# A change to a kernel

A Trainium2 kernel in raw Bass. Each change is traced through the code before it is run; then its result is given, and at the end why.

## The inputs

From the reference program:

~~~python
kernel_name = 'mk_adaln_d1_jaxref_r4_bd4b18'
~~~

The reference program's inputs, by name, type and shape:

~~~text
L0_attn_x: float32 [8, 1024, 256]
L0_attn_A: float32 [256, 256]
L0_attn_B: float32 [256, 256]
L0_attn_C: float32 [256, 256]
L0_attn_gamma: float32 [256]
L0_attn_beta: float32 [256]
L0_ffn_wf: float32 [256, 256]
L0_ffn_uf: float32 [256, 256]
L0_ffn_bf: float32 [256]
L0_ffn_wi: float32 [256, 256]
L0_ffn_ui: float32 [256, 256]
L0_ffn_bi: float32 [256]
L0_ffn_wc: float32 [256, 256]
L0_ffn_uc: float32 [256, 256]
L0_ffn_bc: float32 [256]
L0_ffn_wo: float32 [256, 256]
L0_ffn_uo: float32 [256, 256]
L0_ffn_bo: float32 [256]
L0_ffn_in_c: float32 [256]
L0_c: float32 [8, 256]
L0_wmod: float32 [256, 1536]
~~~

## The kernel

This version passes the check below. Parts that the changes do not touch are left out, as marked.

~~~python
import concourse.bass as bass
from concourse import mybir
from contextlib import ExitStack
class At:
    def __init__(self, i, c):
        self.i, self.c = i, c
    def lin(self, k, c0=0):
        c = k * self.c + c0
        return c if isinstance(self.i, int) else self.i * (2 * k) + c
    def half(self, k, back, c0=0):
        c = k * ((self.c - back) // 2) + c0
        return c if isinstance(self.i, int) else self.i * k + c
def adaln_kernel(nc, x, A, B, C, gamma, beta, wf, uf, bf, wi, ui, bi, wc, uc, bc, wo, uo, bo, in_c, cond, wmod, out):
    f32 = mybir.dt.float32
    f32r = mybir.dt.float32r
    i32 = mybir.dt.int32
    ALU = mybir.AluOpType
    ACT = mybir.ActivationFunctionType
    AX = mybir.AxisListType
    P = 128
    NB, S, D = x.shape
    K = P // NB
    L = S // K
    H = D // P
    SKIP = 8
    PAIRS = L // 2
    SP0 = SKIP // 2
    RP1 = PAIRS - SP0
    W = 2 * D
    GROUP = 8
    NG = PAIRS // GROUP
    GC = 2 * GROUP * K
    RING = 2 * GROUP
    EPS = 1e-5
    TOL = 2.0 ** -18
# ... lines 36 to 38 left out
    TAIL = G0 + PAIRS
    CS = G0 - 1
    R1LAG = 6
    UNITS1 = PAIRS + 4
    RAW = 8
    LATE = ["wf", "wi", "wc", "uf", "ui", "uc", "wo", "uo"]
    LOADS = {1: ["B", "A", "wmod", "C"], 2: ["affine"], 3: ["wf"], 4: ["wi"], 5: ["wc"], 6: ["bias"]}
# ... lines 46 to 48 left out
    h_park = nc.dram_tensor("h_park", [PAIRS, P, W], f32, kind="Internal").ap()
    ctx = ExitStack()
    with ctx:
        def sb(name, shape, dt=f32):
            return ctx.enter_context(nc.sbuf_tensor(name, shape, dt))
        def sem(name):
            return ctx.enter_context(nc.semaphore(name))
# ... lines 56 to 59 left out
        AT = sb("AT", [P, H, D])
        uoT = sb("uoT", [P, H, D])
        SPLIT = ["C", "wf", "wi", "wc", "uf", "ui", "uc", "wo"]
# ... lines 63 to 67 left out
        sbt = sb("sbt", [P, D])
        gbT = sb("gbT", [P, H, NB])
        bias = sb("bias", [P, 4, H])
        c0 = sb("c0", [P, H])
        c0hi = sb("c0hi", [P, H], f32r)
        c0lo = sb("c0lo", [P, H], f32r)
        state = sb("state", [P, PAIRS * W])
        hi = sb("hi", [P, 2, H, NB, GC], f32r)
        lo = sb("lo", [P, 2, H, NB, GC], f32r)
        xin = sb("xin", [P, 2, W])
        htok = sb("htok", [P, 2, W])
# ... lines 79 to 107 left out
        EARLY = ["B", "A", "C"]
        NAMES = EARLY + LATE
# ... lines 110 to 117 left out
        beta_b = state[:, at + D:at + 2 * D]
        cn = state[0:NB, at + W:at + W + D]
        csig = state[0:NB, at + W + D:at + 2 * W]
        at += 2 * W
        scT = state[:, at:at + H * NB].rearrange("p (k b) -> p k b", k=H)
        scE = state[:, at + D:at + D + H * P].rearrange("p (k b n) -> p k b n", k=H, b=NB)
        at += W
        ga = state[:, at:at + D]
        gmag = state[:, at + D:at + 2 * D]
        gs = state[:, at + 2 * D:at + 2 * D + H * NB].rearrange("p (k b) -> p k b", k=H)
        gm = state[:, at + 3 * D:at + 3 * D + H * NB].rearrange("p (k b) -> p k b", k=H)
        def bank(name):
            return ctx.enter_context(nc.psum_tensor(name, [P, 512], f32))
        psR, psC, psT, psF, psI, psG, psW, psO = (bank(n) for n in (
            "psR", "psC", "psT", "psF", "psI", "psG", "psW", "psO"))
        psB = psW
        BANK = dict(zip(NAMES, (psI, psG, psI, psG, psO, psI, psG, psO, psI, psG, psO)))
        def place(name):
            n = NAMES.index(name)
            before = [x for x in range(n) if BANK[NAMES[x]] is BANK[name]]
            last = before[-1] if before else None
            return n, last, sum(x in whi for x in NAMES[:last + 1]) if before else 0
        def nth_split(name):
            return sum(x in whi for x in NAMES[:NAMES.index(name)])
        def whole(name):
            if name == "B":
                return state[:, 0:W].rearrange("p (k d) -> p k d", k=H)
            if name == "C":
                return ow.rearrange("p (k d) -> p k d", k=H)
            return (cst, uvec)[LATE.index(name) % 2][:, :, :]
        def ow_of(u):
            return ow if u < TAIL else (y, h2tok[:, :], ow)[(u - TAIL) % 3]
        def psW_of(u):
            return psW if u < TAIL else (psF, psG, psW)[(u - TAIL) % 3]
        def psO_of(u):
            return psO if u < TAIL else (psI, psO)[(u - TAIL) % 2]
        def back_of(u):
            back = 1 if u <= TAIL else 2
            return back if has(u, O0 + back, PAIRS) and u != TAIL + 1 else None
# ... lines 157 to 164 left out
        q_whi = sem("q_whi")
# ... lines 166 to 171 left out
        q_mod = sem("q_mod")
        q_tab = sem("q_tab")
        q_tables = sem("q_tables")
        a_x = [sem(f"a_xin{i}") for i in range(2)]
# ... lines 176 to 241 left out
        of_start = [*q_w.values(), *q_wm, q_cond, q_affine, q_bias, q_wT, q_whi, q_wcopy, q_wlo, q_sig, q_silu, q_scTp,
                    q_scT, q_mod, q_tab, q_tables, *a_x, a_stats, a_mv, a_ve, a_rstd, a_tmp, a_h, *a_park, a_T, a_hT,
                    a_hl, a_sc, a_B, a_xb, a_r, a_pre, a_tanh, a_end]
        of_middle = [*s_x, *s_h, s_r, s_pre, s_tanh, s_hsh, s_hsl, s_skip, s_C, s_y, s_stA, s_mvA, s_veA, s_rA, s_tmpA,
# ... lines 246 to 250 left out
        def ranges(cuts, end):
            return list(zip(cuts, cuts[1:] + [end]))
# ... lines 253 to 257 left out
        def walk(eng, runs, unit):
            for a, b in runs:
                n = (b - a) // 2
                if n < 2:
                    n = 0
                if n:
                    with eng.Fori(0, n) as i:
                        unit(At(i, a), a)
                        unit(At(i, a + 1), a + 1)
                for c in range(a + 2 * n, b):
                    unit(At(0, c), c)
        def pair1(v, ref, back):
            return v.lin(1, SP0 - back) if ref - back < RP1 else v.lin(1, -RP1 - back)
        def has(ref, first, n):
            return first <= ref < first + n
        def grp(ref):
            return (ref - G0) // GROUP
        def pos(ref):
            return (ref - G0) % GROUP
        def row(v, k, off=0, n=W):
            return state[:, bass.ds(v * W + off, n)] if not isinstance(v, int) else state[:, v * W + off:v * W + off + n]
        def tposed(m):
            return psT[:, m * 2 * P:(m + 1) * 2 * P].rearrange("p (t b k) -> p t b k", t=2, b=NB)
        def ring(buf, v, ref, back, m):
            g, p = (ref - back) // GROUP, v.lin(1, -back - GROUP * ((ref - back) // GROUP))
            part = buf[:, g % 2, m, :, bass.ds(p * (2 * K), 2 * K)]
            return part.rearrange("p b (t k) -> p t b k", t=2)
        def apart(eng):
            eng.sem_inc(s_apart, 1)
        def rounds(eng, body, name):
            left = eng.alloc_register("rounds_" + name)
            eng.reg_mov(left, K)
            with eng.Fori(0, left) as r:
                body()
                eng.wait_ge(k_flag, 1)
                eng.reg_mov(left, eng.value_load(again[0:1, 0:1], min_val=0, max_val=K))
                eng.drain().then_inc(r_over, 1)
                eng.wait_ge(r_next, r + 1)
# ... lines 296 to 315 left out
            def unit1(v, ref):
                if has(ref, 0, PAIRS):
                    if ref >= 2:
                        sp.wait_ge(a_tmp, v.lin(2, -2))
                    p = pair1(v, ref, 0)
                    sp.dma_start(xin[:, ref % 2, :], x_v[:, bass.ds(p * W, W)]).then_inc(a_x[ref % 2], 16)
                if has(ref, 2, PAIRS):
                    sp.wait_ge(a_h, v.lin(2, -2))
                    p = pair1(v, ref, 2)
                    sp.dma_start(h_park[bass.ds(p, 1), :, :].rearrange("o p w -> p (o w)"),
                                 htok[:, ref % 2, :]).then_inc(a_park[ref % 2], 16)
                for what in LOADS.get(ref, []):
                    load(what)
            def clear(sems):
                for s in sems:
                    sp.sem_clear(s)
            def unit2(v, ref):
                if has(ref, 0, PAIRS):
                    if ref >= 2:
                        sp.wait_ge(s_x1, v.lin(2, -2))
                    sp.dma_start(xin[:, ref % 2, :], x_v[:, bass.ds(v.lin(W), W)]).then_inc(s_x[ref % 2], 16)
                    sp.dma_start(htok[:, ref % 2, :],
                                 h_park[bass.ds(v.lin(1), 1), :, :].rearrange("o p w -> p (o w)")).then_inc(s_h[ref % 2], 16)
                if 1 <= ref < len(LATE) - 2:
                    sp.wait_ge(q_wT, len(EARLY) + ref)
                    load(LATE[ref + 2])
                back = back_of(ref)
                if back:
                    sp.wait_ge(s_fin, v.lin(1, 1 - O0 - back))
                    sp.dma_start(out_v[:, bass.ds(v.lin(W, -(O0 + back) * W), W)],
                                 row(v.lin(1, -O0 - back), 1)).then_inc(s_out, 16)
                if ref == TAIL:
                    clear(of_start)
                if ref == TAIL + 4:
                    clear(of_middle)
            left = sp.alloc_register("rounds_sp")
            sp.reg_mov(left, K)
            with sp.Fori(0, left) as r:
                sp.dma_start(cn, cond).then_inc(q_cond, 16)
                sp.dma_start(wm[0], wmod_v[:, :, 0:W]).then_inc(q_wm[0], 16)
                walk(sp, RUNS1, unit1)
                sp.wait_ge(a_park[0], 16 * (PAIRS // 2))
                sp.wait_ge(a_park[1], 16 * (PAIRS // 2))
                sp.wait_ge(a_T, PAIRS)
                walk(sp, RUNS2, unit2)
                sp.wait_ge(s_out, 16 * PAIRS)
                sp.wait_ge(k_flag, 1)
                sp.reg_mov(left, sp.value_load(again[0:1, 0:1], min_val=0, max_val=K))
                sp.wait_ge(r_over, r * 4 + 4)
                apart(sp)
                clear(of_end)
                sp.sem_inc(r_next, 1)
        @block.gpsimd
        def _(pool):
            pool.memset(ident[:, :], 0.0).then_inc(q_ident, 1)
            pool.wait_ge(q_ident, 1)
            pool.affine_select(out=ident[:, :], in_=ident[:, :], compare_op=ALU.not_equal, fill=1.0, base=0,
                               pattern=[[-1, P]], channel_multiplier=1).then_inc(q_ident, 1)
            pool.memset(mhalf[:, :], -0.5).then_inc(q_ident, 1)
            pool.memset(ones[:, :], 1.0).then_inc(q_ident, 1)
            pool.memset(epst[:, :], EPS).then_inc(q_ident, 1)
            pool.memset(h_skip[:, :], 0.0).then_inc(q_ident, 1)
            pool.wait_ge(q_ident, 6)
            def weight(name):
                if name in whi:
                    pool.wait_ge(q_wcopy, nth_split(name) + 1)
                    pool.wait_ge(q_whi, NAMES.index(name) + 1)
                    pool.tensor_tensor(wlo[name][:, :, :], whole(name), whi[name][:, :, :].bitcast(f32),
                                       ALU.subtract).then_inc(q_wlo, 1)
            def unit1(v, ref):
                if ref == 1:
                    weight("B")
                if has(ref, 1, PAIRS):
                    pool.wait_ge(a_mv, v.lin(2))
                    pool.tensor_tensor(ve[:, :], mv[:, :, 1], epst[:, :], ALU.add).then_inc(a_ve, 1)
                    pool.wait_ge(a_ve, v.lin(1))
                    pool.tensor_tensor(rstd[:, :], ve[:, :], mhalf[:, :], ALU.pow).then_inc(a_rstd, 1)
                    if ref == 1:
                        pool.wait_ge(q_tab, 2)
                    for tt in range(2):
                        pool.wait_ge(a_sc, v.lin(2, tt - 1))
                        h = htok[:, (ref - 1) % 2, tt * D:(tt + 1) * D]
                        pool.tensor_tensor(h, h, sa, ALU.add).then_inc(a_h, 1)
                if ref == 2:
                    weight("C")
            def state_low(v, tt):
                pool.wait_ge(s_hsh, v.lin(2, -2 * CS + tt + 1))
                pool.tensor_tensor(hs_lo[:, tt, :, :], hs[:, tt, :, :], hs_hi[:, tt, :, :].bitcast(f32),
                                   ALU.subtract).then_inc(s_hsl, 1)
            def unit2(v, ref):
                if has(ref, 3, PAIRS):
                    pool.wait_ge(s_scB, v.lin(2, -4))
                    h2 = h2tok[:, :].rearrange("p (t d) -> p t d", t=2)
                    pool.tensor_tensor(h2, h2, sbt[:, :].rearrange("p (o d) -> p o d", o=1).broadcast_to([P, 2, D]),
                                       ALU.add).then_inc(s_h2, 1)
                if has(ref, G0 + 1, PAIRS):
                    pool.wait_ge(s_i, v.lin(2, -2 * G0))
                    pool.wait_ge(s_g, v.lin(2, -2 * G0))
                    pool.tensor_tensor(gi[:, :, :], gi[:, :, :], gg[:, :, :], ALU.mult).then_inc(s_ig, 1)
                if has(ref, CS, PAIRS - CS):
                    state_low(v, 0)
                if has(ref, 1, PAIRS):
                    pool.wait_ge(s_x[(ref - 1) % 2], v.half(16, 1, 16))
                    xg = xin[:, (ref - 1) % 2, :].rearrange("p (t d) -> p t d", t=2)
                    pool.tensor_tensor(xg, xg, gab[:, :].rearrange("p (o d) -> p o d", o=1).broadcast_to([P, 2, D]),
                                       ALU.add).then_inc(s_xg, 1)
                if has(ref, 2, PAIRS):
                    pool.wait_ge(s_mvB, v.lin(2, -2))
                    if ref >= 3:
                        pool.wait_ge(s_rA, v.lin(1, -1))
                    pool.tensor_tensor(ve[:, :], mvb[:, :, 1], epst[:, :], ALU.add).then_inc(s_veB, 1)
                    pool.wait_ge(s_veB, v.lin(1, -1))
                    pool.tensor_tensor(rstdb[:, :], ve[:, :], mhalf[:, :], ALU.pow).then_inc(s_rB, 1)
                if has(ref, 1, PAIRS):
                    pool.wait_ge(s_mvA, v.lin(2))
                    if ref >= 2:
                        pool.wait_ge(s_rB, v.lin(1, -1))
                    pool.tensor_tensor(ve[:, :], mv[:, :, 1], epst[:, :], ALU.add).then_inc(s_veA, 1)
                    pool.wait_ge(s_veA, v.lin(1))
                    pool.tensor_tensor(rstd[:, :], ve[:, :], mhalf[:, :], ALU.pow).then_inc(s_rA, 1)
                if has(ref, CS, PAIRS - CS):
                    state_low(v, 1)
                if 1 <= ref <= len(LATE):
                    weight(LATE[ref - 1])
                if has(ref, O0, PAIRS):
                    pool.wait_ge(s_ot, v.lin(1, -O0 + 1))
                    for m in range(H):
                        o4 = ow_of(ref)[:, m * GC:(m + 1) * GC].rearrange("p (t b k) -> p t b k", t=2, b=NB)
                        g4 = gbT[:, m:m + 1, :].rearrange("p o (b k) -> p o b k", k=1).broadcast_to([P, 2, NB, K])
                        pool.tensor_tensor(o4, o4, g4, ALU.mult).then_inc(s_ob, 1)
            def body():
                walk(pool, RUNS1, unit1)
                pool.wait_ge(q_tab, 16)
                walk(pool, RUNS2, unit2)
            rounds(pool, body, "pool")
        @block.scalar
        def _(act):
            act.wait_ge(q_ident, 6)
            act.activation(cnt[:, :], ones[:, :], ACT.Sigmoid).then_inc(q_table, 1)
            act.wait_ge(q_table, 1)
            def weight(name):
                act.wait_ge(q_wT, NAMES.index(name) + 1)
                if name in whi:
                    if name in LATE[2:]:
                        act.wait_ge(q_wlo, LATE.index(name) + 1)
                    act.activation(whole(name), BANK[name][:, :].rearrange("p (k d) -> p k d", k=H), ACT.Copy).then_inc(q_wcopy, 1)
                dst = {"A": AT, "uo": uoT}.get(name)
                dst = whi[name] if dst is None else dst
                act.activation(dst[:, :, :], BANK[name][:, :].rearrange("p (k d) -> p k d", k=H), ACT.Copy).then_inc(q_whi, 1)
            def prepare():
                act.wait_ge(q_cond, 16)
                act.activation(csig, cn, ACT.Sigmoid).then_inc(q_sig, 1)
                weight("B")
                weight("A")
            def tanhs(sem_in, sem_out, v, tt, back, apart):
                if not apart:
                    act.wait_ge(sem_in, v.lin(4, -4 * back + 2 * tt + H))
                    act.activation(hs[:, tt, :, :], pre[:, :].rearrange("p (m n) -> p m n", m=H), ACT.Tanh).then_inc(sem_out, H)
                    return
                for m in range(H):
                    act.wait_ge(sem_in, v.lin(4, -4 * back + 2 * tt + m + 1))
                    act.activation(hs[:, tt, m, :], pre[:, m * P:(m + 1) * P], ACT.Tanh).then_inc(sem_out, 1)
            def unit1(v, ref):
                rec = has(ref, R1LAG, RP1)
                if rec:
                    tanhs(a_pre, a_tanh, v, 0, R1LAG, True)
                if has(ref, 3, PAIRS):
                    act.wait_ge(a_T, v.lin(1, -2))
                    if ref >= 5:
                        act.wait_ge(a_B, v.lin(1, -4))
                    act.activation(hmT_hi[:, (ref - 3) % 2, :], (psT, psC)[(ref - 3) % 2][:, :], ACT.Copy).then_inc(a_hT, 1)
                if rec:
                    tanhs(a_pre, a_tanh, v, 1, R1LAG, True)
                if has(ref, 4, PAIRS):
                    act.wait_ge(a_B, v.lin(1, -3))
                    act.activation(row(pair1(v, ref, 4), 1), psB[:, :], ACT.Copy).then_inc(a_xb, 1)
                if has(ref, 1, PAIRS):
                    act.wait_ge(a_rstd, v.lin(1))
                    for tt in range(2):
                        act.wait_ge(a_tmp, v.lin(2, tt - 1))
                        h = htok[:, (ref - 1) % 2, tt * D:(tt + 1) * D]
                        act.activation(h, h, ACT.Copy, scale=rstd[:, tt:tt + 1]).then_inc(a_sc, 1)
                if ref == 1:
                    weight("C")
            def state_of(v, ref, tt):
                if ref > CS:
                    act.wait_ge(s_hsl, v.lin(2, -2 * CS + tt - 1))
                if ref < G0:
                    for m in range(H):
                        act.wait_ge(s_r, v.lin(4, 2 * tt + m + 1))
                        act.activation(hs[:, tt, m, :], (psR, psF)[m][:, 0:P], ACT.Tanh).then_inc(s_tanh, 1)
                else:
                    tanhs(s_pre, s_tanh, v, tt, G0, False)
                if ref >= CS:
                    act.wait_ge(s_tanh, v.lin(4, 2 * tt + 2))
                    if ref > CS:
                        act.wait_ge(s_C, v.lin(1))
                    act.activation(hs_hi[:, tt, :, :], hs[:, tt, :, :], ACT.Copy).then_inc(s_hsh, 1)
            def unit2(v, ref):
                if 1 <= ref <= len(LATE):
                    weight(LATE[ref - 1])
                if has(ref, 0, PAIRS):
                    state_of(v, ref, 0)
                if has(ref, G0 + 1, PAIRS) and pos(ref - 1) < GROUP - 1:
                    act.wait_ge(s_c, v.lin(1, -G0))
                    act.activation(chi[:, :, :], cst[:, :, :], ACT.Copy).then_inc(s_chi, 1)
                if has(ref, 3, PAIRS):
                    act.wait_ge(s_T, v.lin(1, -2))
                    for m in range(H):
                        act.activation(ring(hi, v, ref, 3, m), tposed(m), ACT.Copy).then_inc(s_hi, 1)
                if has(ref, 0, PAIRS):
                    state_of(v, ref, 1)
                if has(ref, O0, PAIRS) and pos(ref) == 0:
                    act.wait_ge(s_U, (ref - O0) // GROUP + 1)
                    if ref > O0:
                        act.wait_ge(s_ws, 2 * (ref - O0))
                    for m in range(H):
                        act.activation(uvec[:, m, :], psC[:, m * GC:(m + 1) * GC], ACT.Identity,
                                       bias=bias[:, 3, m:m + 1]).then_inc(s_u, 1)
                if has(ref, 2, PAIRS):
                    act.wait_ge(s_rB, v.lin(1, -1))
                    for tt in range(2):
                        act.wait_ge(s_tmpB, v.lin(2, tt - 3))
                        h2 = h2tok[:, tt * D:(tt + 1) * D]
                        act.activation(h2, h2, ACT.Copy, scale=rstdb[:, tt:tt + 1]).then_inc(s_scB, 1)
                if has(ref, O0, PAIRS):
                    act.wait_ge(s_ws, v.lin(2, -2 * O0 + 2))
                    act.activation(ow_of(ref), ow_of(ref), ACT.Tanh).then_inc(s_ot, 1)
                if has(ref, G0, PAIRS):
                    if ref > G0:
                        act.wait_ge(s_c, v.lin(1, -G0))
                    for n, (dst, src, fn, s) in enumerate(((gf, psF, ACT.Sigmoid, s_f), (gi, psI, ACT.Sigmoid, s_i),
                                                           (gg, psG, ACT.Tanh, s_g))):
                        act.wait_ge(s_gate, v.lin(3, -3 * G0 + n + 1))
                        for m in range(H):
                            act.activation(dst[:, m, :], src[:, m * GC:(m + 1) * GC], fn,
                                           bias=bias[:, n, m:m + 1]).then_inc(s, 1)
            def body():
                prepare()
                walk(act, RUNS1, unit1)
                act.wait_ge(q_bias, 16 * 5)
                walk(act, RUNS2, unit2)
            rounds(act, body, "act")
        @block.vector
        def _(dve):
            dve.wait_ge(q_ident, 6)
            n_tab = [0]
            def halfw(t, tt):
                return t[:, tt * D:(tt + 1) * D]
            def tab(ins):
                n_tab[0] += 1
                ins.then_inc(q_tab, 1)
            def tabs_done():
                dve.wait_ge(q_tab, n_tab[0])
            def prepare():
                dve.wait_ge(q_sig, 1)
                dve.tensor_tensor(csig, cn, csig, ALU.mult).then_inc(q_silu, 1)
                dve.wait_ge(q_scTp, 1)
                dve.tensor_copy(scT, psR[:, 0:H * NB].rearrange("p (k b) -> p k b", k=H)).then_inc(q_scT, 1)
                dve.tensor_copy(scE, psR[:, 0:H * NB].rearrange("p (k b o) -> p k b o", k=H, o=1)
                                .broadcast_to([P, H, NB, K])).then_inc(q_scT, 1)
                dve.wait_ge(a_x[0], 16)
                for tt in range(2):
                    dve.bn_stats(st[:, tt, :], halfw(xin[:, 0, :], tt)).then_inc(a_stats, 1)
                dve.wait_ge(q_mod, 1)
                tab(dve.tensor_scalar(ca1, psC[:, D:W], 1.0, None, ALU.add))
                tab(dve.tensor_copy(sa, psC[:, 0:D]))
                tabs_done()
            def tables():
                dve.wait_ge(q_mod, 4)
                tab(dve.tensor_copy(sbt[:, :], psO[:, D:W]))
                tab(dve.tensor_scalar(cb1[:, :], psF[:, 0:D], 1.0, None, ALU.add))
                gbp = psR[:, D:D + H * NB].rearrange("p (k b) -> p k b", k=H)
                for src, up, down in ((psO[:, 0:D], ga, gmag), (gbp, gs, gm)):
                    tab(dve.tensor_scalar(up, src, 0.25, None, ALU.max))
                    tab(dve.tensor_scalar(down, src, -0.25, None, ALU.min))
                tabs_done()
                for src, up, down in ((psO[:, 0:D], ga, gmag), (gbp, gs, gm)):
                    tab(dve.scalar_tensor_tensor(up, src, 0.0, up, ALU.is_ge, ALU.mult))
                    tab(dve.scalar_tensor_tensor(down, src, 0.0, down, ALU.is_lt, ALU.mult))
                tabs_done()
                tab(dve.tensor_tensor(ga, ga, gmag, ALU.add))
                tab(dve.tensor_tensor(gbT[:, :, :], gs, gm, ALU.add))
                tabs_done()
                dve.wait_ge(q_affine, 16 * 2)
                tab(dve.tensor_tensor(gag[:, :], ga, gamma_b, ALU.mult))
                tab(dve.tensor_tensor(gab[:, :], ga, beta_b, ALU.mult))
                tabs_done()
            def initial():
                dve.wait_ge(q_bias, 16 * 5)
                tab(dve.tensor_copy(c0hi[:, :], c0[:, :]))
                tabs_done()
                dve.tensor_tensor(c0lo[:, :], c0[:, :], c0hi[:, :].bitcast(f32), ALU.subtract).then_inc(q_tables, 1)
            def adds(sem_in, sem_out, v, tt, back, p, apart):
                if not apart:
                    dve.wait_ge(sem_in, v.lin(4, -4 * back + 2 * tt + H))
                    xb = row(p, 1).rearrange("p (m t n) -> p m t n", m=H, t=2)[:, :, tt, :]
                    dve.tensor_tensor(pre[:, :].rearrange("p (m n) -> p m n", m=H),
                                      psR[:, 0:D].rearrange("p (m n) -> p m n", m=H), xb, ALU.add).then_inc(sem_out, H)
                    return
                for m in range(H):
                    dve.wait_ge(sem_in, v.lin(4, -4 * back + 2 * tt + m + 1))
                    xb = row(p, 1, m * 2 * P + tt * P, P)
                    dve.tensor_tensor(pre[:, m * P:(m + 1) * P], (psR, psF)[m][:, 0:P], xb, ALU.add).then_inc(sem_out, 1)
            def unit1(v, ref):
                rec, norm = has(ref, R1LAG, RP1), has(ref, 1, PAIRS)
                src, dst = xin[:, (ref - 1) % 2, :], htok[:, (ref - 1) % 2, :]
                def count(tt):
                    if has(ref, 1, PAIRS - 1):
                        if tt == 0:
                            dve.wait_ge(a_x[ref % 2], v.half(16, 0, 16))
                            dve.wait_ge(a_mv, v.lin(2))
                            apart(dve)
                        dve.bn_stats(st[:, tt, :], halfw(xin[:, ref % 2, :], tt)).then_inc(a_stats, 1)
                if rec:
                    dve.wait_ge(a_xb, v.lin(1, 1 - R1LAG))
                    adds(a_r, a_pre, v, 0, R1LAG, v.lin(1, SP0 - R1LAG), True)
                if norm:
                    dve.wait_ge(a_stats, v.lin(2))
                    if ref >= 2:
                        dve.wait_ge(a_ve, v.lin(1, -1))
                    apart(dve)
                    for tt in range(2):
                        dve.bn_aggr(mv[:, tt, :], st[:, tt, :]).then_inc(a_mv, 1)
                    if ref >= 3:
                        dve.wait_ge(a_T, v.lin(1, -2))
                        dve.wait_ge(a_park[(ref - 1) % 2], v.half(16, 1))
                    for tt in range(2):
                        dve.wait_ge(a_mv, v.lin(2, tt - 1))
                        dve.scalar_tensor_tensor(halfw(dst, tt), halfw(src, tt), mv[:, tt, 0:1], ca1,
                                                 ALU.subtract, ALU.mult).then_inc(a_tmp, 1)
                if rec:
                    adds(a_r, a_pre, v, 1, R1LAG, v.lin(1, SP0 - R1LAG), True)
                if has(ref, 3, PAIRS):
                    dve.wait_ge(a_hT, v.lin(1, -2))
                    dve.tensor_tensor(hmT_lo[:, (ref - 3) % 2, :], (psT, psC)[(ref - 3) % 2][:, :], hmT_hi[:, (ref - 3) % 2, :].bitcast(f32),
                                      ALU.subtract).then_inc(a_hl, 1)
                count(0)
                count(1)
                if ref == 3:
                    tables()
            def unit2(v, ref):
                rec, post, outp = has(ref, 0, PAIRS), has(ref, 1, PAIRS), has(ref, O0, PAIRS)
                bk = (ref - 1) % 2
                if rec:
                    if ref >= G0:
                        adds(s_r, s_pre, v, 0, 0, v.lin(1), False)
                if has(ref, G0 + 1, PAIRS):
                    dve.wait_ge(s_fc, v.lin(1, -G0))
                    dve.wait_ge(s_ig, v.lin(1, -G0))
                    dve.tensor_tensor(cst[:, :, :], gf[:, :, :], gi[:, :, :], ALU.add).then_inc(s_c, 1)
                if post:
                    dve.wait_ge(s_C, v.lin(1))
                    dve.wait_ge(s_h[bk], v.half(16, 1, 16))
                    dve.tensor_tensor(y, psC[:, :], htok[:, bk, :], ALU.add).then_inc(s_y, 1)
                if has(ref, G0 + 1, PAIRS) and pos(ref - 1) < GROUP - 1:
                    dve.wait_ge(s_c, v.lin(1, -G0))
                    dve.wait_ge(s_chi, v.lin(1, -G0 - grp(ref - 1)))
                    dve.tensor_tensor(clo[:, :, :], cst[:, :, :], chi[:, :, :].bitcast(f32), ALU.subtract).then_inc(s_clo, 1)
                if has(ref, 2, PAIRS):
                    dve.wait_ge(s_stB, v.lin(2, -2))
                    if ref >= 3:
                        dve.wait_ge(s_veB, v.lin(1, -2))
                    apart(dve)
                    for tt in range(2):
                        dve.bn_aggr(mvb[:, tt, :], stb[:, tt, :]).then_inc(s_mvB, 1)
                if post:
                    dve.wait_ge(s_y, v.lin(1))
                    apart(dve)
                    for tt in range(2):
                        dve.bn_stats(st[:, tt, :], halfw(y, tt)).then_inc(s_stA, 1)
                if has(ref, 2, PAIRS):
                    if ref >= 3:
                        dve.wait_ge(s_T, v.lin(1, -2))
                    for tt in range(2):
                        dve.wait_ge(s_mvB, v.lin(2, tt - 3))
                        dve.scalar_tensor_tensor(halfw(h2tok, tt), row(v.lin(1, -2), 1, tt * D, D), mvb[:, tt, 0:1],
                                                 cb1[:, :], ALU.subtract, ALU.mult).then_inc(s_tmpB, 1)
                if post:
                    dve.wait_ge(s_stA, v.lin(2))
                    apart(dve)
                    for tt in range(2):
                        dve.bn_aggr(mv[:, tt, :], st[:, tt, :]).then_inc(s_mvA, 1)
                    dve.wait_ge(s_mvA, v.lin(2))
                    for tt in range(2):
                        dve.scalar_tensor_tensor(halfw(y, tt), halfw(y, tt), mv[:, tt, 0:1], gag[:, :],
                                                 ALU.subtract, ALU.mult).then_inc(s_tmpA, 1)
                if rec:
                    if ref >= G0:
                        adds(s_r, s_pre, v, 1, 0, v.lin(1), False)
                    if ref == SP0 - 1:
                        dve.wait_ge(s_tanh, 4 * SP0)
                        dve.tensor_copy(h_skip[:, :].rearrange("p (m n) -> p m n", m=H), hs[:, 1, :, :]).then_inc(s_skip, 1)
                if has(ref, 3, PAIRS):
                    for m in range(H):
# ... lines 711 to 725 left out
                if outp:
# ... lines 727 to 734 left out
                    for m in range(H):
                        dve.tensor_tensor(
                            ow_of(ref)[:, m * GC:(m + 1) * GC].rearrange("p (t b k) -> p b t k", t=2, b=NB),
                            psW_of(ref)[:, m * GC:(m + 1) * GC].rearrange("p (b t k) -> p b t k", b=NB, t=2),
                            uvec[:, m:m + 1, bass.ds(p * (2 * K), 2 * K)].rearrange("p o (t k) -> p o t k", t=2)
                            .broadcast_to([P, NB, 2, K]),
                            ALU.add).then_inc(s_ws, 1)
                back = back_of(ref)
# ... lines 743 to 765 left out
                if ref == TAIL - 1:
                    dve.wait_ge(k_sum, 1)
                    dve.tensor_scalar(miss[:, :], psR[0:1, 0:1], P * D - 0.5, float(K), ALU.is_lt, ALU.mult).then_inc(k_diff, 1)
                    dve.wait_ge(k_diff, 5)
                    dve.tensor_copy(again[:, :], miss[:, :]).then_inc(k_flag, 1)
            def body():
# ... lines 772 to 777 left out
                dve.wait_ge(a_end, 2)
                to = hs[:, 1, :, :].rearrange("p m (b k) -> p (m b) k", b=NB)
                dve.tensor_copy(to[:, :, 1:K], h_end[:, :].rearrange("p (m k) -> p m k", k=K)[:, :, 0:K - 1]).then_inc(a_end, 1)
                dve.memset(to[:, :, 0:1], 0.0).then_inc(a_end, 1)
# ... lines 782 to 785 left out
        def _(pe):
            pe.wait_ge(q_ident, 6)
            def table(j, ps):
                pe.wait_ge(q_wm[j], 16)
                for k in range(H):
                    last = pe.matmul(ps[:, :], scE[:, k, :, :].rearrange("p b n -> p (b n)"), wm[j][:, k, :],
                                     start=(k == 0), stop=(k == H - 1))
                last.then_inc(q_mod, 1)
            def weight(name):
                pe.wait_ge(q_w[name], 16)
                n, last, split = place(name)
                if last is None and BANK[name] is psO:
                    pe.wait_ge(q_tab, 14)
                if last is not None:
                    pe.wait_ge(q_whi, last + 1)
                    if split:
                        pe.wait_ge(q_wcopy, split)
                for k in range(H):
                    for m in range(H):
                        ins = pe.transpose(BANK[name][:, k * D + m * P:k * D + (m + 1) * P],
                                           raw[name][:, m, k * P:(k + 1) * P], ident[:, :])
                ins.then_inc(q_wT, 1)
            def prepare():
                pe.wait_ge(q_silu, 1)
                for k in range(H):
                    last = pe.transpose(psR[:, k * NB:(k + 1) * NB], csig[:, k * P:(k + 1) * P], ident[0:NB, 0:NB])
                last.then_inc(q_scTp, 1)
                pe.wait_ge(q_scT, 2)
                table(0, psC)
                weight("B")
                weight("A")
            def tables():
                table(1, psO)
                table(2, psF)
                for m in range(H):
                    for k in range(H):
                        last = pe.matmul(psR[:, D + m * NB:D + (m + 1) * NB], wm[2][:, k, D + m * P:D + (m + 1) * P],
                                         scT[:, k, :], start=(k == 0), stop=(k == H - 1))
                last.then_inc(q_mod, 1)
            def recur(sem_in, sem_free, sem_out, v, tt, back, first, apart, xb=None):
                for k in range(H):
                    if not first:
                        pe.wait_ge(sem_in, v.lin(4, -4 * back + 2 * tt - 1 + k))
                    for m in range(H):
                        if k == 0 and m == 1 and apart and not first:
                            pe.wait_ge(sem_free, v.lin(4, -4 * back + 2 * tt))
                        ps = (psR, psF)[m][:, 0:P] if apart else psR[:, m * P:(m + 1) * P]
                        ins = pe.matmul(ps, AT[:, k, m * P:(m + 1) * P], hs[:, 1 - tt, k, :],
                                        start=(k == 0 and (apart or m == 0)),
                                        stop=(k == H - 1 and (apart or m == H - 1) and xb is None), skip_group_check=True)
                        if k == H - 1 and xb is not None:
                            ins = pe.matmul(ps, ident[:, :], xb(m), start=False, stop=True, skip_group_check=True)
                        if k == H - 1 and apart:
                            ins.then_inc(sem_out, 1)
                if not apart:
                    ins.then_inc(sem_out, H)
            def unit1(v, ref):
                rec = has(ref, R1LAG, RP1)
                if rec:
                    if ref == R1LAG:
                        pe.wait_ge(a_end, 1)
                        pe.wait_ge(q_whi, 2)
                    recur(a_tanh, a_pre, a_r, v, 0, R1LAG, ref == R1LAG, True)
                def times_b(back, first, end):
                    if not has(ref, back, PAIRS):
                        return
                    if first == 0:
                        if ref == back:
                            pe.wait_ge(q_whi, 1)
                            pe.wait_ge(q_wlo, 1)
                        else:
                            pe.wait_ge(a_xb, v.lin(1, -back))
                        pe.wait_ge(a_hT, v.lin(1, 1 - back))
                        pe.wait_ge(a_hl, v.lin(1, 1 - back))
                    for n in range(first, end):
                        m, k = n // (3 * H), n // 3 % H
                        w, h = ((whi, hmT_hi), (whi, hmT_lo), (wlo, hmT_hi))[n % 3]
                        last = pe.matmul(psB[:, m * 2 * P:(m + 1) * 2 * P], w["B"][:, k, m * P:(m + 1) * P],
                                         h[:, (ref - back) % 2, k * 2 * P:(k + 1) * 2 * P],
                                         start=(n % (3 * H) == 0), stop=(n % (3 * H) == 3 * H - 1))
                    if end == 3 * H * H:
                        last.then_inc(a_B, 1)
                times_b(4, 0, 8)
                if rec:
                    recur(a_tanh, a_pre, a_r, v, 1, R1LAG, False, True)
                times_b(4, 8, 3 * H * H)
                if has(ref, 2, PAIRS):
                    if ref >= 4:
                        pe.wait_ge(a_hT, v.lin(1, -3))
                        pe.wait_ge(a_hl, v.lin(1, -3))
                    for tt in range(2):
                        pe.wait_ge(a_h, v.lin(2, tt - 3))
                        for m in range(H):
                            last = pe.transpose((psT, psC)[ref % 2][:, m * 2 * P + tt * P:m * 2 * P + (tt + 1) * P],
                                                htok[:, ref % 2, tt * D + m * P:tt * D + (m + 1) * P], ident[:, :])
                    last.then_inc(a_T, 1)
                if ref == 0:
                    tables()
                if ref == 1:
                    weight("C")
            def split3(ps, name, xhi, xlo, start, stop):
                n = 0
                for m in range(H):
                    for k in range(H):
                        for w, xx in ((whi, xhi), (whi, xlo), (wlo, xhi)):
                            n += 1
                            last = pe.matmul(ps[:, m * GC:(m + 1) * GC], w[name][:, k, m * P:(m + 1) * P], xx(k),
                                             start=(start and n == 1), stop=(stop and n == 6 * H), skip_group_check=True)
                return last
            def unit2(v, ref):
                rec, gates = has(ref, 0, PAIRS), has(ref, G0, PAIRS)
                g, b = grp(ref), v.lin(1, -G0 - GROUP * grp(ref))
                def project(tt, back):
                    if ref - back < CS:
                        pe.wait_ge(s_tanh, v.lin(4, -4 * back + 2 * tt + 2))
                        for k in range(H):
                            last = pe.matmul(psC[:, tt * D:(tt + 1) * D], hs[:, tt, k, :], whole("C")[:, k, :],
                                             start=(k == 0), stop=(k == H - 1))
                        return last
                    pe.wait_ge(s_hsh, v.lin(2, -2 * back - 2 * CS + tt + 1))
                    pe.wait_ge(s_hsl, v.lin(2, -2 * back - 2 * CS + tt + 1))
                    n = 0
                    for k in range(H):
                        for h, c in ((hs_hi, whi), (hs_hi, wlo), (hs_lo, whi)):
                            n += 1
                            last = pe.matmul(psC[:, tt * D:(tt + 1) * D], h[:, tt, k, :], c["C"][:, k, :],
                                             start=(n == 1), stop=(n == 3 * H))
                    return last
                def again_h(tt):
                    if ref < G0:
                        recur(s_tanh, s_tanh, s_r, v, tt, 0, ref == 0 and tt == 0, True,
                              lambda m: row(v.lin(1), 1, m * 2 * P + tt * P, P))
                    else:
                        recur(s_tanh, s_tanh, s_r, v, tt, 0, False, False)
                def gate_x(n):
                    if not gates:
                        return
                    if n == 0 and pos(ref) == 0:
                        pe.wait_ge(s_hi, 2 * GROUP * (g + 1))
                        pe.wait_ge(s_lo, 2 * GROUP * (g + 1))
                    if ref > G0:
                        pe.wait_ge((s_f, s_i, s_g)[n], v.lin(2, -2 * G0))
                    split3((psF, psI, psG)[n], ("wf", "wi", "wc")[n],
                           lambda k: hi[:, g % 2, k, bass.ds(b, 1), :].rearrange("p o n -> p (o n)"),
                           lambda k: lo[:, g % 2, k, bass.ds(b, 1), :].rearrange("p o n -> p (o n)"), True, False)
                def gate_c(n):
                    if not gates:
                        return
                    if pos(ref) == 0:
                        xhi, xlo = (lambda k: c0hi[:, k:k + 1].broadcast_to([P, GC])), (lambda k: c0lo[:, k:k + 1].broadcast_to([P, GC]))
                    else:
                        xhi, xlo = (lambda k: chi[:, k, :]), (lambda k: clo[:, k, :])
                        if n == 0:
                            pe.wait_ge(s_chi, v.lin(1, -G0 - g))
                            pe.wait_ge(s_clo, v.lin(1, -G0 - g))
                    split3((psF, psI, psG)[n], ("uf", "ui", "uc")[n], xhi, xlo, False, True).then_inc(s_gate, 1)
# ... lines 942 to 985 left out
                if ref == PAIRS + 2:
                    pe.wait_ge(k_diff, 4)
                    pe.matmul(psR[0:1, 0:1], cnt[:, :], ones[:, :], start=True, stop=True).then_inc(k_sum, 1)
                if has(ref, O0, PAIRS) and pos(ref) == 0:
                    pe.wait_ge(s_c, ref - G0)
# ... lines 991 to 1004 left out
                if ref < len(LATE):
                    weight(LATE[ref])
                gate_c(0)
                gate_c(1)
                gate_c(2)
            def body():
                prepare()
                walk(pe, RUNS1, unit1)
                pe.wait_ge(q_whi, len(EARLY))
                pe.wait_ge(q_wlo, 2)
                walk(pe, RUNS2, unit2)
            rounds(pe, body, "pe")
_INS = ["L0_attn_x", "L0_attn_A", "L0_attn_B", "L0_attn_C", "L0_attn_gamma", "L0_attn_beta",
        "L0_ffn_wf", "L0_ffn_uf", "L0_ffn_bf", "L0_ffn_wi", "L0_ffn_ui", "L0_ffn_bi", "L0_ffn_wc", "L0_ffn_uc",
        "L0_ffn_bc", "L0_ffn_wo", "L0_ffn_uo", "L0_ffn_bo", "L0_ffn_in_c", "L0_c", "L0_wmod"]
def kernel(**inputs):
# ... lines 1021 to 1026 left out
    for name in _INS:
        a = _np.ascontiguousarray(inputs[name])
        arrays[f"in_{name}_dram"] = a
        args.append(nc.dram_tensor(f"in_{name}_dram", a.shape, _mybir.dt.from_np(a.dtype), kind="ExternalInput").ap())
    shape = inputs["L0_attn_x"].shape
    args.append(nc.dram_tensor("out_0_dram", shape, _mybir.dt.float32, kind="ExternalOutput").ap())
# ... lines 1033 to 1036 left out
~~~

## The check

Each version is built for the chip and then run in the instruction-level simulator with its race detector on. The run must end, and the outputs must be finite and agree with the reference within bounds. A version can fail by a data race, a semaphore race, a deadlock, NaN or inf, wrong values, a read of memory that it has not written, or a refusal by the build. The simulator fills memory that was never written with NaN and refuses most reads of bytes that still belong to an earlier tile.

## Change 1, to the kernel above

~~~diff
--- before.py
+++ after.py
@@ -383,8 +383,6 @@
                     pool.tensor_tensor(wlo[name][:, :, :], whole(name), whi[name][:, :, :].bitcast(f32),
                                        ALU.subtract).then_inc(q_wlo, 1)
             def unit1(v, ref):
-                if ref == 1:
-                    weight("B")
                 if has(ref, 1, PAIRS):
                     pool.wait_ge(a_mv, v.lin(2))
                     pool.tensor_tensor(ve[:, :], mv[:, :, 1], epst[:, :], ALU.add).then_inc(a_ve, 1)
@@ -396,8 +394,8 @@
                         pool.wait_ge(a_sc, v.lin(2, tt - 1))
                         h = htok[:, (ref - 1) % 2, tt * D:(tt + 1) * D]
                         pool.tensor_tensor(h, h, sa, ALU.add).then_inc(a_h, 1)
-                if ref == 2:
-                    weight("C")
+                if ref in (1, 4):
+                    weight({1: "B", 4: "C"}[ref])
             def state_low(v, tt):
                 pool.wait_ge(s_hsh, v.lin(2, -2 * CS + tt + 1))
                 pool.tensor_tensor(hs_lo[:, tt, :, :], hs[:, tt, :, :], hs_hi[:, tt, :, :].bitcast(f32),
@@ -495,7 +493,7 @@
                         act.wait_ge(a_tmp, v.lin(2, tt - 1))
                         h = htok[:, (ref - 1) % 2, tt * D:(tt + 1) * D]
                         act.activation(h, h, ACT.Copy, scale=rstd[:, tt:tt + 1]).then_inc(a_sc, 1)
-                if ref == 1:
+                if ref == 3:
                     weight("C")
             def state_of(v, ref, tt):
                 if ref > CS:
@@ -589,6 +587,8 @@
                 for src, up, down in ((psO[:, 0:D], ga, gmag), (gbp, gs, gm)):
                     tab(dve.tensor_scalar(up, src, 0.25, None, ALU.max))
                     tab(dve.tensor_scalar(down, src, -0.25, None, ALU.min))
+            def more_tables():
+                gbp = psR[:, D:D + H * NB].rearrange("p (k b) -> p k b", k=H)
                 tabs_done()
                 for src, up, down in ((psO[:, 0:D], ga, gmag), (gbp, gs, gm)):
                     tab(dve.scalar_tensor_tensor(up, src, 0.0, up, ALU.is_ge, ALU.mult))
@@ -637,6 +637,8 @@
                     apart(dve)
                     for tt in range(2):
                         dve.bn_aggr(mv[:, tt, :], st[:, tt, :]).then_inc(a_mv, 1)
+                    if ref == 3:
+                        tables()
                     if ref >= 3:
                         dve.wait_ge(a_T, v.lin(1, -2))
                         dve.wait_ge(a_park[(ref - 1) % 2], v.half(16, 1))
@@ -652,8 +654,8 @@
                                       ALU.subtract).then_inc(a_hl, 1)
                 count(0)
                 count(1)
-                if ref == 3:
-                    tables()
+                if ref == 4:
+                    more_tables()
             def unit2(v, ref):
                 rec, post, outp = has(ref, 0, PAIRS), has(ref, 1, PAIRS), has(ref, O0, PAIRS)
                 bk = (ref - 1) % 2
@@ -881,7 +883,7 @@
                     last.then_inc(a_T, 1)
                 if ref == 0:
                     tables()
-                if ref == 1:
+                if ref == 3:
                     weight("C")
             def split3(ps, name, xhi, xlo, start, stop):
                 n = 0
~~~

### Trace

1. The diff, hunk by hunk.
- Pool `unit1`: `weight("B")` leaves the head of ref 1; touches `wlo["B"]`, `q_wcopy`, `q_whi`, `q_wlo`.
- Pool `unit1`: B goes to the end of ref 1, C from ref 2 to ref 4; touches `wlo["C"]`, `ow`.
- ACT `unit1`: `weight("C")` from ref 1 to ref 3; touches psI, `ow`, `whi["C"]`, `q_wT`, `q_wcopy`, `q_whi`.
- DVE `tables` is cut after six `tab` calls; the rest becomes `more_tables`; touches psO, psF, psR, `ga`, `gmag`, `gs`, `gm`, `gbT`, `gag`, `gab`, `q_tab`.
- DVE `unit1`: `tables()` moves up inside ref 3, after `bn_aggr`.
- DVE `unit1`: `more_tables()` at the end of ref 4.
- PE `unit1`: `weight("C")` from ref 1 to ref 3; psI, `raw["C"]`, `q_w["C"]`.

2. The `q_tab` count. `prepare` gives 2, `tables` 2 + 4, total 8. `more_tables` gives 4 (12), 2 (14), 2 (16). The order of increments is unchanged, so `pe.wait_ge(q_tab, 14)` and `pool.wait_ge(q_tab, 16)` mean the same instructions. The tracing order stays tables, more_tables, so `n_tab` runs on correctly. `more_tables` begins with `tabs_done()` at 8, which orders the writes of `ga`, `gmag`, `gs`, `gm` before their reads.

3. Does a cycle form around C? PE at the end of ref 3: `place("C")` gives n = 2, last = 0 (B, psI), split = 1. It waits `q_whi >= 1` and `q_wcopy >= 1`, both raised in ACT `prepare`. ACT ref 3 waits `a_T >= 1` (PE ref 2), `a_rstd >= 3`, `a_tmp >= 5, 6`, then `q_wT >= 3`. PE ref 3 needs `a_h >= 3, 4` from pool ref 2, which needs ACT ref 2 only. PE therefore reaches its C transposes without ACT ref 3. Pool ref 4 waits `a_sc >= 7, 8` (ACT ref 4), so ACT's C copies are already issued when it waits `q_wcopy >= 2`, `q_whi >= 3`. No cycle.

4. Pool B at the end of ref 1. The first reader is `times_b(4, 0, 8)` at ref 4 with `pe.wait_ge(q_wlo, 1)`. B is still the first `q_wlo` increment and C the second, met by `pe.wait_ge(q_wlo, 2)` before `RUNS2`. `whole("B")` is `state[:, 0:W]`, row 0. ACT overwrites row `pair1(v, ref, 4)`: ref 4 gives SP0 = 4; row 0 comes at ref - 4 = RP1. Every such write follows `a_B`, which follows the `q_wlo >= 1` wait, so the pool read is complete.

5. DVE `tables()` earlier in ref 3. It waits `q_mod >= 4`, raised by PE at the end of ref 0 after `q_wm[1]`, `q_wm[2]`. Those loads are at SP ref 1 ("wmod"), independent of DVE ref 3. Neighbours: `bn_aggr` before, and the `scalar_tensor_tensor` after keeps `dve.wait_ge(a_mv, ...)`. The moved instructions read psO, psF and psR; no other engine touches these banks between PE ref 0 and ref 6.

6. Are psR and psF safe from the recurrence while `more_tables` reads? It reads `psO[:, 0:D]` and `gbp` in psR at increments 9 to 12. PE writes `psR[:, 0:P]` and `psF[:, 0:P]` first at ref 6 = R1LAG, after `a_end >= 1` and `q_whi >= 2`; neither is tied to DVE ref 4. The order must come from earlier PE waits. PE ref 5 waits `a_hl >= v.lin(1, -3)` = 2, raised in DVE ref 4 before `more_tables`; that does not help. PE ref 5 `times_b` waits `a_hl >= 5 + 1 - 4` = 2 as well. PE ref 5 transposes wait `a_h >= 2*5 + tt - 3` = 7, 8, from pool ref 4, from `a_sc` 7, 8 (ACT ref 4), from `a_tmp` 7, 8, raised in DVE ref 4, again before `more_tables` at the end of that unit.

7. The same chain in the passing version: `tables()` ended DVE ref 3 with `tabs_done()`, so `a_tmp` 7, 8 in DVE ref 4 followed it, and PE ref 5 learned of it. With the move by one unit, that chain needs `a_tmp` 9, 10 (DVE ref 5), `a_h` 9, 10, which PE waits for only at the transposes at the end of ref 6. The first `recur` stands at the head of ref 6.

8. Other routes to PE before that `recur`. `a_xb` at PE ref 5: `v.lin(1, -4)` = 1, ACT ref 4, before anything from DVE ref 5. `a_hT >= 2` at PE ref 5: ACT ref 4. `q_whi >= 2`: ACT `prepare`. `a_end >= 1`: its raising line is not printed; the printed DVE body waits `a_end >= 2` and adds two more. If it sits in the DVE body before the walk, it is raised before ref 0; it cannot come after the walk, since DVE ref 6 waits `a_r` from this `recur`. With `first` true, `recur` skips `sem_in` and `sem_free`. So on the printed lines the matmul into `psR[:, 0:P]` at ref 6 has no wait behind DVE's `scalar_tensor_tensor` reads of `psR[:, D:D + H*NB]`.

9. Do the bytes overlap? W = 512 columns fill a bank, so D = 256, H = 2. PE writes columns 0 to 127; DVE reads from column 256. The bytes are disjoint, but the bank and all four quadrants are shared. The Trainium skill, page "PSUM — Partial Sum Buffer", states that two engines on one bank and quadrant collide even on disjoint columns, and that guarding goes by bank, not address. In time, PE ref 5 can finish after ACT and pool ref 4 while DVE, held by `a_x` and `count`, is only entering `more_tables`; overlap is possible, and the pair is unordered on every schedule. psF is read only in `tables` (ref 3); `tabs_done()` is missing there, and whether the `a_tmp` increments that follow it in queue order cover it is left open.

10. Remaining places. psO: next written by `weight("uc")`... the first psO user is index 4, "wi", behind `q_tab >= 14`, which covers increments 9, 10. The scratch `ga`, `gs`, `gm` in `state`, now live until DVE ref 4 ends: their offset `at` is left out, so whether ACT's row writes at ref 4 onward (rows 4, 5) meet them cannot be formed. `ow` and `raw["C"]` definitions and `load` are left out; a later load reusing C's raw slot, now read at ref 3, cannot be judged. The cuts of `RUNS1` are left out; refs 3 and 4 were special-cased in loads and tables already, and `LOADS` names refs up to 6, so they must be unrolled.

11. Weighing. No deadlock or count mismatch was found. The chain that ordered DVE's psR reads before PE's first recurrence write is lost by the one-unit delay (steps 6 to 9). The forecast is a data race as a PSUM bank conflict on psR between `more_tables` and `recur` at ref 6. A pass remains possible if the unprinted `a_end` increment lies later in DVE's stream or disjoint columns are tolerated.

Verdict before the run: it fails with a data race (chance of passing: 33 in 100).

### Result

The version failed with a data race.

~~~text
PsumBankConflict: PSUM bank conflict (core 0): PE WRITE(psR) and the earlier DVE READ(psR) both use PSUM bank 0, partitions 0-31, and nothing orders them: the earlier instruction is DVE instruction #44 and engine PE is only synchronized with DVE instructions through #38.
Prior Instruction I-3012 : DVE TensorScalarPtr out=[dt.float32@state_set+11008:[[16384, 128], [1, 16]]] in=[dt.float32@psR_set+256:[[512, 128], [1, 16]], 0, dt.float32@state_set+11008:[[16384, 128], [1, 16]]] op0=AluOpType.is_lt reverse0=False op1=AluOpType.mult reverse1=False apply_transpose=False is_tensor_scalar_addr=False is_scalar_tensor_tensor=True is_tensor_tensor_scan=False negate_second_output=False  update:S[q_tab]++1
Current Instruction I-5433 :  PE Matmult wait:S[q_whi]>=2 out=[dt.float32@psR_set:[[512, 128], [1, 128]]] in=[dt.float32@hs_set+256:[[512, 128], [1, 128]], dt.float32@AT_set:[[512, 128], [1, 128]]] start_tensor_calc=True stop_tensor_calc=False tile_size=(128, 128) tile_position=(0, 0) 
~~~

## Trying a fix

Step 8 found it. The message's DVE #44, an `is_lt` read at `psR_set+256`, is the `gm` line raising `q_tab` to 12; PE, synchronized through #38, starts the recurrence's psR write after `q_whi>=2`. PE must wait for 12, which also covers psF's read.

~~~diff
--- before.py
+++ after.py
@@ -847,4 +847,5 @@
                     if ref == R1LAG:
                         pe.wait_ge(a_end, 1)
+                        pe.wait_ge(q_tab, 12)
                         pe.wait_ge(q_whi, 2)
                     recur(a_tanh, a_pre, a_r, v, 0, R1LAG, ref == R1LAG, True)
~~~

The wait for 12 puts every psR and psF table read before the first recurrence write. Increments 13 and later follow DVE's own wait for 12, so the count is sound. DVE ref 4 needs nothing from PE ref 6, so no cycle forms. The main remaining risk is a second fault around C's raw slot, whose load is not printed. Chance of passing: 87 in 100.

The patched version passed the check.

The run confirms that the added wait for `q_tab` 12 removes the conflict; the patched version was not run on a chip. The patch cures the fault: it orders DVE's last psR table reads before the first recurrence write and adds no wider barrier. It gives up a possible overlap of `more_tables()` up to increment 12 with PE's instructions from that write on. The forecast's second fault around C's raw slot rests on left-out lines.

## Why change 1 failed

The deciding rule is in the Trainium skill, "PSUM — Partial Sum Buffer": PSUM is guarded by bank and quadrant, not by address. Before the change, `tables()` finished in DVE's ref 3, so the later `a_tmp`, `a_sc` and `a_h` waits carried the order to PE.

A chip is exposed too: that page says an overlap raises `PSUM_COLLISION` and readers mostly get wrong data. Whether the two overlap in time there: not run.

The trace in hindsight. Steps 6 to 8 decided it; step 9 supplied the bank rule. A clause of step 10 is false: it first names `weight("uc")` as the next writer of psO, but `BANK` gives "uc" (index 8) psI; the step's own correction to "wi" is right.

Step 8 rested on the unprinted `a_end` increment; the message shows it does not cover the read. It also settles step 11's doubt: disjoint columns are not tolerated.

Step 9 raised a second suspicion, psF read in `tables` without `tabs_done()`. The message clears it for the check: that read, increment 4 in ref 3, lies before the DVE instruction through which PE is already synchronized, likely the ref 4 subtraction that raises `a_hl` to 2. Step 10 left the `state` scratch, `raw["C"]` and the `RUNS1` cuts open on left-out lines; they stand unchanged in the patched version, which passes the check.

To carry over. When a PSUM access moves to a later pipeline unit in raw Bass, find the next access by another engine to the same bank and quadrant, read or write, whatever its columns, and list the waits ahead of it. Check that one of them leads back to the moved access or to a later compute instruction or drain of its engine, since an order inherited through a chain of other semaphores can be lost by a shift of one unit.
